# A change to a kernel

A Trainium2 kernel in raw Bass. Each change is traced through the code before it is run; then its result is given, and at the end why.

## The inputs

The reference program's inputs, by name, type and shape:

~~~text
x: float32 [4, 256, 256]
ctx_512: float32 [4, 256, 64]
L0_attn_Wv: float32 [256, 256]
L0_attn_Wg: float32 [256, 256]
L0_attn_bg: float32 [256]
L0_attn_Wq: float32 [256, 256]
L0_attn_bq: float32 [256]
L0_attn_Wo: float32 [256, 256]
L0_xattn_W_k: float32 [64, 64]
L0_xattn_b_k: float32 [64]
L0_xattn_ln_gamma: float32 [256]
L0_xattn_ln_beta: float32 [256]
L0_ffn_router_w: float32 [256, 8]
L0_ffn_gate_w: float32 [8, 256, 256]
L0_ffn_up_w: float32 [8, 256, 256]
L0_ffn_down_w: float32 [8, 256, 256]
L0_ffn_shared_gate_w: float32 [256, 256]
L0_ffn_shared_up_w: float32 [256, 256]
L0_ffn_shared_down_w: float32 [256, 256]
~~~

## The kernel

This version passes the check below. Parts that the changes do not touch are left out, as marked.

~~~python
from contextlib import ExitStack
import concourse.bass as bass
from concourse import mybir
from concourse.alu_op_type import AluOpType as ALU
ACT = mybir.ActivationFunctionType
AX = mybir.AxisListType
F32 = mybir.dt.float32
F32R = mybir.dt.float32r
BF16 = mybir.dt.bfloat16
U32 = mybir.dt.uint32
I32 = mybir.dt.int32
P = 128
LN_EPS = 1e-5
SIM_EPS = 1e-6
DECAY = 0.95
PE_ORDER = """
# ... lines 17 to 26 stand in the diff
    gate_tanh:0 norm1:1 query_tanh:0 turned1_hi:1 weight_hi:3 norm1:2 kv_bias:0 query_tanh:1
    turned1_hi:2 kv_bias:1 weight_hi:4 gate_tanh:1 turned2:0 turned_kv:0 weight_hi:5 weight_hi:6
# ... lines 29 to 38 stand in the diff
    stats1:0 norm1:0 weight_lo:0 weight_lo:1 turned1_lo:0 stats1:1 weight_lo:2 stats1:2 turned1_lo:1
# ... lines 40 to 48 stand in the diff
    rstd1:0 rstd1:1 rstd1:2 weight_lo:3 rstd1:3 sim_eps:0 weight_lo:4 weight_lo:5 weight_lo:6
    centre:0 sim_rstd:0 weight_lo:7 sim_eps:1 centre:1 weight_lo:8 weight_lo:9 sim_rstd:1 centre:2
    weight_lo:10 weight_lo:11 weight_lo:12 sim_eps:2 rstd3:0 sim_rstd:2 weight_lo:13 row_meta:0
    sim_eps:3 scatter:0 sim_rstd:3 centre:3 rstd3:1 weight_lo:14 row_meta:1 scatter:1 rstd3:2
    row_meta:2 scatter:2 rstd3:3 row_meta:3 weight_lo:15 scatter:3 weight_lo:16 weight_lo:17
    weight_lo:18 weight_lo:19 weight_lo:20
""".split()
def steps_of(order):
    for item in order:
        name, _, n = item.partition(":")
        yield name, int(n)
def decoder_kernel(nc, x, ctx_in, Wv, Wg, bg, Wq, bq, Wo, W_k, b_k, gamma, beta,
                   router_w, gate_w, up_w, down_w, sh_gate_w, sh_up_w, sh_down_w, out):
    B, S, D = x.shape
    C = ctx_in.shape[2]
    E = router_w.shape[1]
    KT = D // P
    TB = S // P
    NT = B * TB
    N = B * S
# ... lines 69 to 84 left out
    with ExitStack() as ctx:
        def sb(name, shape, dt=F32):
            return ctx.enter_context(nc.sbuf_tensor(name, shape, dt))
        def bank(name):
            return ctx.enter_context(nc.psum_tensor(name, [P, 512], F32))
        def sem(name):
            return ctx.enter_context(nc.semaphore(name))
        res = sb("res", [P, NT, D])
        xs = sb("xs", [P, NT, W])
        xn1 = sb("xn1", [P, 2, TB, D])
        hrow = sb("hrow", [P, 2, TB, D])
        xT1_hi = sb("xT1_hi", [P, 2, KT, S], F32R)
        xT1_lo = sb("xT1_lo", [P, 2, KT, S], F32R)
        xT2 = sb("xT2", [P, 2, KT, S])
        xT3_hi = sb("xT3_hi", [P, 2, KT, S], F32R)
        xT3_lo = sb("xT3_lo", [P, 2, KT, S], F32R)
# ... lines 101 to 108 stand in the diff
        dn = sb("dn", [P, E, KT, D])
        kvT_all = sb("kvT_all", [C, B, S])
        kv_rows = sb("kv_rows", [P, B, KT, C])
        mixT = sb("mixT", [C, 2, S])
        kv_sum = sb("kv_sum", [C, B])
        kv_mean = sb("kv_mean", [C, B])
        stage = sb("stage", [P, RING, KT, D])
        tg = sb("tg", [P, KT, S])
        tq = sb("tq", [P, 2, KT, S])
        z = sb("z", [P, TB, S])
        ez = sb("ez", [P, TB, S])
        hs = xn1
        ctx_nat = ez[:, :, :].rearrange("p i (t c) -> p (i t) c", c=C)
        wk_nat = sb("wk_nat", [C, C])
        wkT = sb("wkT", [C, C])
        bk = sb("bk", [C, 1])
        hb = sb("hb", [P, 2, KT])
        gam = sb("gam", [P, S])
        bet = sb("bet", [P, S])
        decay = sb("decay", [P, S])
        pad = sb("pad", [P, W])
        ident = sb("ident", [P, P])
        below = sb("below", [P, P], BF16)
# ... lines 132 to 139 stand in the diff
        io_s = sb("io_s", [1, NS])
        bn = sb("bn", [P, 4, B, TB, 6])
        mv = sb("mv", [P, 4, B, TB, 2])
        vareps = sb("vareps", [P, 4, B, TB])
        rstd = sb("rstd", [P, 4, B, TB])
        shift = sb("shift", [P, 4, B, TB])
        eps_row = sb("eps_row", [P, B, TB])
        nmax = sb("nmax", [P, B, TB])
        ssum = sb("ssum", [P, B, TB])
        rsum = sb("rsum", [P, B, TB])
        mx = sb("mx", [P, B, TB])
        sct = sb("sct", [P, B, TB])
        score = sb("score", [P, B, TB])
        ssq = sb("ssq", [P, B, TB])
        half_r2 = sb("half_r2", [P, B, TB])
        minus_m = sb("minus_m", [P, B, TB])
# ... lines 156 to 165 left out
        cmp_s = sb("cmp_s", [1, NS, E])
        preceding = sb("preceding", [1, NS])
        tr_f = sb("tr_f", [1, NS])
        te = sb("te", [1, NS], I32)
        tr = sb("tr", [1, NS], I32)
        cnt = sb("cnt", [1, E], I32)
        tid = sb("tid", [P, NS], U32)
        xg = xs
        xgT_hi, xgT_lo = xT1_hi[:, :, :, 0:P], xT1_lo[:, :, :, 0:P]
# ... lines 175 to 185 stand in the diff
        spare = 2 * TB * E
        def ps_row(n):
            nonlocal spare
            spare += n
            return bT[0:1, spare - n:spare]
        ntile, tile_s, te_f, offset = ps_row(E), ps_row(NS), ps_row(NS), ps_row(NS)
        psX, psH, psGU, psY = [psT, psS], [psU, psM], [bG, bQ], [psV, psO]
        x_in = [sem(f"x_in{b}") for b in range(B)]
        small_in = {n: sem(f"{n}_in") for n in ("wk", "ctx", "bk", "bias", "wo", "gamma", "beta", "rw", "shd", "dn")}
        stage_in = [sem(f"stage_in{r}") for r in range(RING)]
        unit_hi, proj_lo, unit_lo = sem("unit_hi"), sem("proj_lo"), sem("unit_lo")
        ident_raw, ident_made, below_raw, consts_made = sem("ident_raw"), sem("ident_made"), sem("below_raw"), sem("consts_made")
        dve_consts, rows_raw, rows_ready, pad_made = sem("dve_consts"), sem("rows_raw"), sem("rows_ready"), sem("pad_made")
        half_bias, rw_split = sem("half_bias"), sem("rw_split")
        KINDS = LN1, LN2, SIM, LN3 = range(4)
        bn_raw, stats, eps_added, rstd_made, negated, shift_made = ([sem(f"{n}{kind}") for kind in KINDS] for n in
                                                           ("bn_raw", "stats", "eps_added", "rstd_made", "negated", "shift_made"))
        names = ("xn1_made", "t1_done", "xT1_hi_made", "xT1_lo_made", "g_done", "q_done", "v_done",
                 "tg_made", "tq_made", "stored", "scanned", "loaded", "o_done",
                 "x2_made", "t2_done", "xT2_made", "mix_done", "mixT_made", "sim_done", "scaled",
                 "z_made", "exp_made", "rsum_made", "centred", "x3_made", "squared",
                 "t3_done", "xT3_hi_made", "xT3_lo_made", "lg_done",
                 "minus_made", "mean_made", "mx_made", "sct_made", "score_made", "scale_made", "meta_made", "half_r2_made", "cand_made", "idx_made", "onehot_made",
                 "rank_done", "row_made", "row_picked", "dest_summed", "dest_made",
                 "shared_done", "th_made", "ht_made", "h_made", "hs_done", "hs_made", "sd_done", "base_made")
        sm = {n: sem(n) for n in names}
        wk_t, wkT_made = sem("wk_t"), sem("wkT_made")
        ctx_t, ctxT_made, kv_done, kvT_made = ([sem(f"{n}{h}") for h in range(2)]
                                               for n in ("ctx_t", "ctxT_made", "kv_done", "kvT_made"))
        kv_rows_done, kv_rows_made = sem("kv_rows_done"), sem("kv_rows_made")
        kv_mean_made, kv_centred, eps_row_made = sem("kv_mean_made"), [sem(f"kv_centred{h}") for h in range(2)], sem("eps_row_made")
# ... lines 217 to 228 left out
        units += [(rows(w), shw_hi[:, :, i * D:(i + 1) * D], shw_lo[:, :, i * D:(i + 1) * D]) for i, w in enumerate((sh_gate_w, sh_up_w))]
# ... lines 230 to 232 left out
        SHARED_LO = 2
        def f32(ap):
            return ap.bitcast(F32)
        def ctxT(b):
            return xs[0:C, b, 0:S]
        def kvT(b):
            return kvT_all[:, b, :]
# ... lines 240 to 245 left out
        block = ctx.enter_context(nc.Block())
        @block.sync
        def _(sp):
            def load_x(b):
                sp.dma_start(res[:, b * TB:(b + 1) * TB, :], x[b].rearrange("(t p) d -> p t d", p=P)).then_inc(x_in[b], 16)
            def load_unit(n):
                if n >= RING:
# ... lines 253 to 256 left out
                    else:
                        sp.wait_ge(unit_lo, old - PROJ + 1)
# ... lines 259 to 265 left out
            load("ctx", ctx_nat, ctx_in.rearrange("b (t p) c -> p (b t) c", p=P))
            load("wk", wk_nat[:, :], W_k)
            load("bias", hb[:, 0, :], bg.rearrange("(m p) -> p m", p=P), True)
            load("bias", hb[:, 1, :], bq.rearrange("(m p) -> p m", p=P), True)
            load("bk", bk[:, :], b_k.rearrange("(p o) -> p o", o=1))
# ... lines 271 to 274 left out
            load("gamma", gam[:, :], gamma.unsqueeze(0).to_broadcast([P, S]))
            load("beta", bet[:, :], beta.unsqueeze(0).to_broadcast([P, S]))
            load("rw", rw[:, :, :], router_w.rearrange("(k p) e -> p k e", p=P))
# ... lines 278 to 287 left out
            def store_base(b):
                sp.wait_ge(sm["base_made"], (b + 1) * TB)
                sp.dma_start(out_rows[b * S:(b + 1) * S, :].rearrange("(t p) d -> p t d", p=P),
# ... lines 291 to 293 left out
            def first_rows(s, n):
                _, values = nc.values_load_multi_w_load_instructions(
                    tr[0:1, bass.ds(s, n)], engines=[mybir.EngineType.SP], min_val=0, max_val=E * REGION,
                    skip_runtime_bounds_check_because="slot_table's rows start a tile of a region or the padding behind them")
# ... lines 298 to 307 left out
            for b in range(B):
# ... lines 309 to 321 left out
        def _(pool):
            g = nc.gpsimd
            g.memset(ident[:, :], 0.0).then_inc(ident_raw, 1)
            g.memset(expo[:, :], -0.5).then_inc(ident_raw, 1)
            pool.wait_ge(ident_raw, 2)
            g.affine_select(out=ident[:, :], in_=ident[:, :], compare_op=ALU.not_equal, fill=1.0, base=0,
# ... lines 328 to 339 left out
            def sim_eps(b):
                pool.wait_ge(stats[LN2], b + 1)
                g.tensor_scalar(eps_row[:, b, :], mv[:, LN2, b, :, 1], SIM_EPS / SIM_SCALE ** 2, LN_EPS * SIM_EPS / SIM_SCALE ** 2,
                                ALU.mult, ALU.add).then_inc(eps_row_made, 1)
            def rsqrt(kind, b):
                pool.wait_ge(stats[kind], b + 1)
                if kind == SIM:
                    pool.wait_ge(eps_row_made, b + 1)
                    g.tensor_tensor(vareps[:, kind, b, :], mv[:, kind, b, :, 1], eps_row[:, b, :], ALU.add).then_inc(eps_added[kind], 1)
                else:
                    g.tensor_scalar(vareps[:, kind, b, :], mv[:, kind, b, :, 1], LN_EPS, None, ALU.add).then_inc(eps_added[kind], 1)
                if kind != SIM and (kind, b) != (LN1, 0):
                    g.tensor_scalar(shift[:, kind, b, :], mv[:, kind, b, :, 0], -1.0, None, ALU.mult).then_inc(negated[kind], 1)
                pool.wait_ge(eps_added[kind], b + 1)
                g.tensor_tensor(rstd[:, kind, b, :], vareps[:, kind, b, :], expo[:, :], ALU.pow).then_inc(rstd_made[kind], 1)
                if kind != SIM and (kind, b) != (LN1, 0):
                    pool.wait_ge(negated[kind], b + 1 if kind != LN1 else b)
                    pool.wait_ge(rstd_made[kind], b + 1)
                    g.tensor_tensor(shift[:, kind, b, :], shift[:, kind, b, :], rstd[:, kind, b, :],
                                    ALU.mult).then_inc(shift_made[kind], 1)
            def centre(b):
# ... lines 361 to 363 left out
                g.tensor_scalar(minus_m[:, b, :], mv[:, LN2, b, :, 0], -1.0, -1.0 / S, ALU.mult, ALU.add).then_inc(sm["minus_made"], 1)
                for i in range(TB):
                    last = g.tensor_scalar(xs[:, b * TB + i, D + 3:D + 4], mv[:, LN2, b, i, 0:1], 1.0 / S, None, ALU.add)
                last.then_inc(sm["mean_made"], 1)
            def rstd3(b):
                pool.wait_ge(sm["squared"], (b + 1) * TB)
                g.tensor_scalar(vareps[:, LN3, b, :], ssq[:, b, :], 4.0 / D, 4.0 * LN_EPS, ALU.mult, ALU.add).then_inc(eps_added[LN3], 1)
                pool.wait_ge(eps_added[LN3], b + 1)
                g.tensor_tensor(rstd[:, LN3, b, :], vareps[:, LN3, b, :], expo[:, :], ALU.pow).then_inc(rstd_made[LN3], 1)
                pool.wait_ge(rstd_made[LN3], b + 1)
                g.tensor_tensor(half_r2[:, b, :], rstd[:, LN3, b, :], rstd[:, LN3, b, :], ALU.mult).then_inc(sm["half_r2_made"], 1)
            def row_meta(b):
                tiles = slice(b * TB, (b + 1) * TB)
                pool.wait_ge(sm["sct_made"], b + 1)
                pool.wait_ge(rstd_made[LN3], b + 1)
                g.tensor_scalar(score[:, b, :], sct[:, b, :], 0.5, 0.5, ALU.mult, ALU.add).then_inc(sm["score_made"], 1)
                pool.wait_ge(sm["score_made"], b + 1)
                pool.wait_ge(rows_ready, 1)
                g.tensor_tensor(xs[:, tiles, D + 1], score[:, b, :], rstd[:, LN3, b, :], ALU.mult).then_inc(sm["scale_made"], 1)
                pool.wait_ge(sm["scale_made"], b + 1)
                g.tensor_tensor(xs[:, tiles, D + 2], xs[:, tiles, D + 1], xs[:, tiles, D + 1], ALU.mult).then_inc(sm["meta_made"], 1)
# ... lines 385 to 391 left out
            def weight_lo(n):
                pool.wait_ge(unit_hi, n + 1)
                g.tensor_tensor(units[n][2], stage[:, n % RING], f32(units[n][1]), ALU.subtract).then_inc(unit_lo, 1)
# ... lines 395 to 401 left out
            def add_rows(s):
                pool.wait_ge(tid_made, s + 1)
                pool.wait_ge(y_made, s + 1)
                g.indirect_dma_start(out_rows, bass.IndirectOffsetOnAxis(tid[:, s:s + 1], 0), ry[:, s % TILE_RING, :], None,
                                     bounds_check=N - 1, oob_is_err=False, compute_op=ALU.add).then_inc(added[s % TILE_RING], 16)
            pool.wait_ge(base_out, 16 * B)
# ... lines 408 to 412 left out
        def _(act):
            a = nc.scalar
            def normalise(kind, b, dst, made):
                act.wait_ge(shift_made[kind], b + 1 if kind != LN1 else b)
                for i in range(TB):
                    last = a.activation(dst[:, i, :], res[:, b * TB + i, :], ACT.Identity, bias=shift[:, kind, b, i:i + 1],
                                        scale=rstd[:, kind, b, i:i + 1])
# ... lines 420 to 426 left out
            def centred(b):
                act.wait_ge(sm["minus_made"], b + 1)
                act.wait_ge(sm["x2_made"], (b + 1) * TB)
# ... lines 430 to 432 left out
                for i in range(TB):
                    last = a.activation(xs[:, b * TB + i, 0:D], res[:, b * TB + i, :], ACT.Identity, bias=minus_m[:, b, i:i + 1])
                last.then_inc(sm["centred"], 1)
            def squares(b):
# ... lines 437 to 441 left out
            def weight_hi(n):
                act.wait_ge(stage_in[n % RING], 16 * (n // RING + 1))
                a.copy(units[n][1], stage[:, n % RING]).then_inc(unit_hi, 1)
            def turned_wk(_):
                act.wait_ge(wk_t, 1)
                a.copy(wkT[:, :], bM[0:C, 0:C]).then_inc(wkT_made, 1)
            def turned_ctx(h):
                act.wait_ge(ctx_t[h], 1)
                if h == 0:
                    act.wait_ge(rows_ready, 1)
                a.copy(xs[0:C, 2 * h:2 * h + 2, 0:S], (psO, psS)[h][0:C]).then_inc(ctxT_made[h], 1)
            def kv_bias(h):
# ... lines 454 to 460 stand in the diff
                act.wait_ge(kv_rows_done, 1)
                a.copy(kv_rows[:, :, :, :], ps_kv).then_inc(kv_rows_made, 1)
            def mixed(b):
                act.wait_ge(sm["mix_done"], b + 1)
                if b >= 2:
                    act.wait_ge(sm["sim_done"], b - 1)
                a.copy(mixT[:, b % 2, :], bU[0:C, 0:S]).then_inc(sm["mixT_made"], 1)
            def turned1_hi(b):
                act.wait_ge(sm["t1_done"], b + 1)
# ... lines 470 to 473 left out
                a.copy(xT1_hi[:, b % 2], psT).then_inc(sm["xT1_hi_made"], 1)
            def halve_biases():
                act.wait_ge(small_in["bias"], 32)
                a.mul(hb[:, :, :], hb[:, :, :], 0.5).then_inc(half_bias, 1)
                act.wait_ge(half_bias, 1)
            def gate_tanh(b):
# ... lines 480 to 482 left out
                for m in range(KT):
                    last = a.activation(tg[:, m, :], psG[:, m, :], ACT.Tanh, bias=hb[:, 0, m:m + 1], scale=0.5)
                last.then_inc(sm["tg_made"], 1)
            def query_tanh(b):
# ... lines 487 to 489 left out
                for m in range(KT):
                    last = a.activation(tq[:, b % 2, m, :], psQ[:, m, :], ACT.Tanh, bias=hb[:, 1, m:m + 1], scale=0.5)
                last.then_inc(sm["tq_made"], 1)
            def turned2(b):
# ... lines 494 to 496 left out
                a.copy(xT2[:, b % 2], psU).then_inc(sm["xT2_made"], 1)
            def softmax_exp(b):
                act.wait_ge(sm["z_made"], b + 1)
                if b >= 1:
                    act.wait_ge(sm["x3_made"], b * TB)
                for i in range(TB):
                    last = a.activation(ez[:, i, :], z[:, i, :], ACT.Exp, bias=nmax[:, b, i:i + 1],
                                        scale=-1.0, accum_out=ssum[:, b, i:i + 1])
                last.then_inc(sm["exp_made"], 1)
            def turned3_hi(b):
# ... lines 507 to 513 stand in the diff
                act.wait_ge(rstd_made[LN3], b + 1)
                for i in range(TB):
                    last = a.activation(sct[:, b, i:i + 1], mx[:, b, i:i + 1], ACT.Tanh, scale=rstd[:, LN3, b, i:i + 1])
                last.then_inc(sm["sct_made"], 1)
            def shared_tanh(b):
# ... lines 519 to 533 stand in the diff
                     "turned3_hi": turned3_hi, "score_tanh": score_tanh,
                     "shared_tanh": shared_tanh, "shared_turned": shared_turned}
            halved = False
            for name, n in steps_of(ACT_ORDER):
                if name in ("gate_tanh", "query_tanh") and not halved:
                    halve_biases()
                    halved = True
                if (name, n) == ("shared_tanh", B - 1):
                    act.wait_ge(pad_made, 1)
# ... lines 543 to 545 left out
            def rows_hi(s, r, reused):
# ... lines 547 to 549 left out
                a.copy(xgT_hi[:, r], psX[r][:, :, 0:P]).then_inc(xg_hi_made, 1)
            def tile_tanh(s, r, reused):
# ... lines 552 to 555 left out
                a.activation(rh[:, r, :], psGU[r][:, 0:D], ACT.Tanh, scale=meta[:, s, 0:1]).then_inc(rth_made, 1)
            def hidden_copy(s, r, reused):
# ... lines 558 to 560 left out
                a.copy(hT[:, r], psH[r][:, :, 0:P]).then_inc(hT_made, 1)
            def result(s, r, q, n):
# ... lines 563 to 565 left out
                a.activation(ry[:, q, :], psY[r][:, 0, :], ACT.Identity, bias=meta[:, s, 2:3], scale=meta[:, s, 1:2]).then_inc(y_made, 1)
# ... lines 567 to 582 left out
        def _(dve):
# ... lines 584 to 602 left out
            def norm1(b):
                dve.wait_ge(rstd_made[LN1], b + 1)
                for i in range(TB):
                    last = v.tensor_scalar(xn1[:, b % 2, i, :], res[:, b * TB + i, :], mv[:, LN1, b, i, 0:1],
                                           rstd[:, LN1, b, i:i + 1], ALU.subtract, ALU.mult)
                last.then_inc(sm["xn1_made"], 1)
            def weight_lo(n):
                dve.wait_ge(unit_hi, n + 1)
                v.tensor_tensor(units[n][2], stage[:, n % RING], f32(units[n][1]), ALU.subtract).then_inc(proj_lo, 1)
            def turned1_lo(b):
                dve.wait_ge(sm["xT1_hi_made"], b + 1)
                v.tensor_tensor(xT1_lo[:, b % 2], psT, f32(xT1_hi[:, b % 2]), ALU.subtract).then_inc(sm["xT1_lo_made"], 1)
            def turned3_lo(b):
                dve.wait_ge(sm["xT3_hi_made"], b + 1)
                v.tensor_tensor(xT3_lo[:, b % 2], psM, f32(xT3_hi[:, b % 2]), ALU.subtract).then_inc(sm["xT3_lo_made"], 1)
            def memory(b):
                q = tq[:, b % 2]
                dve.wait_ge(sm["tg_made"], b + 1)
                dve.wait_ge(sm["v_done"], b + 1)
                for m in range(KT):
                    v.scalar_tensor_tensor(psV[:, m, :], tg[:, m, :], 1.0, psV[:, m, :], ALU.add, ALU.mult).then_inc(sm["stored"], 1)
                for m in range(KT):
                    dve.wait_ge(sm["stored"], b * KT + m + 1)
                    v.tensor_tensor_scan(psV[:, m, :], decay[:, :], psV[:, m, :], 0.0, ALU.mult, ALU.add).then_inc(sm["scanned"], 1)
                dve.wait_ge(sm["tq_made"], b + 1)
                for m in range(KT):
                    dve.wait_ge(sm["scanned"], b * KT + m + 1)
                    last = v.scalar_tensor_tensor(q[:, m, :], q[:, m, :], 1.0, psV[:, m, :], ALU.add, ALU.mult)
                last.then_inc(sm["loaded"], 1)
            def residual2(b):
                dve.wait_ge(sm["o_done"], b + 1)
                for i in range(TB):
                    t = b * TB + i
                    v.scalar_tensor_tensor(res[:, t, :], psO[:, i, :], MEM_SCALE, res[:, t, :], ALU.mult, ALU.add).then_inc(sm["x2_made"], 1)
                statistics(LN2, b, lambda i: res[:, b * TB + i, :], "x2_made")
            def sim_stats(b):
                dve.wait_ge(sm["sim_done"], b + 1)
                statistics(SIM, b, lambda i: psS[:, i, :])
            def centre_kv(h):
# ... lines 642 to 649 stand in the diff
                    dve.wait_ge(small_in["gamma"], 16)
                    dve.wait_ge(small_in["beta"], 16)
                dve.wait_ge(rstd_made[SIM], b + 1)
                for i in range(TB):
                    last = v.scalar_tensor_tensor(psS[:, i, :], psS[:, i, :], rstd[:, SIM, b, i:i + 1], gam[:, :],
                                                  ALU.mult, ALU.mult)
                last.then_inc(sm["scaled"], 1)
                dve.wait_ge(sm["scaled"], b + 1)
                if b >= 1:
                    dve.wait_ge(sm["exp_made"], b)
                for i in range(TB):
                    last = v.tensor_tensor_reduce(z[:, i, :], psS[:, i, :], bet[:, :], -1.0, LARGE, ALU.add, ALU.min,
                                                  nmax[:, b, i:i + 1])
                last.then_inc(sm["z_made"], 1)
            def residual3(b):
# ... lines 665 to 667 left out
                dve.wait_ge(sm["centred"], b + 1)
                for i in range(TB):
                    t = b * TB + i
                    v.scalar_tensor_tensor(xs[:, t, 0:D], ez[:, i, :], rsum[:, b, i:i + 1], xs[:, t, 0:D],
                                           ALU.mult, ALU.add).then_inc(sm["x3_made"], 1)
            def route(b):
                n = b + 1
                dve.wait_ge(sm["lg_done"], n)
                v.tensor_reduce(mx[:, b, :], ps_lg, AX.X, ALU.max).then_inc(sm["mx_made"], 1)
                dve.wait_ge(sm["mx_made"], n)
                dve.wait_ge(consts_made, 1)
                for i in range(TB):
                    last = v.scalar_tensor_tensor(ps_lg[:, i, :], ps_lg[:, i, :], mx[:, b, i:i + 1], io_e8[:, i, :], ALU.is_equal, ALU.mult)
                last.then_inc(sm["cand_made"], 1)
                dve.wait_ge(sm["cand_made"], n)
                v.tensor_reduce(idx[:, :], ps_lg, AX.X, ALU.min).then_inc(sm["idx_made"], 1)
                dve.wait_ge(sm["idx_made"], n)
                v.tensor_tensor(onehot[:, b * TB:(b + 1) * TB, :], ps_lg, idx[:, :].unsqueeze(2).to_broadcast([P, TB, E]),
                                ALU.is_equal).then_inc(sm["onehot_made"], 1)
            def destination(b):
# ... lines 688 to 690 left out
                if b == B - 1:
                    v.tensor_copy(cnt[:, :], ps_count[0:1, :]).then_inc(counts_made, 1)
                v.tensor_tensor(ps_rank, ps_rank, io_reg[:, :, :], ALU.add).then_inc(sm["row_made"], 1)
                dve.wait_ge(sm["row_made"], n)
                v.tensor_tensor(row_e[:, :, :], ps_rank, onehot[:, tiles, :], ALU.mult).then_inc(sm["row_picked"], 1)
                dve.wait_ge(sm["row_picked"], n)
                v.tensor_reduce(dest_f[:, tiles], row_e[:, :, :], AX.X, ALU.add).then_inc(sm["dest_summed"], 1)
                dve.wait_ge(sm["dest_summed"], n)
                v.tensor_copy(dest[:, tiles], dest_f[:, tiles]).then_inc(sm["dest_made"], 1)
            def slot_table(_):
                step = [0]
                dve.wait_ge(sm["rank_done"], B)
# ... lines 703 to 707 left out
                link(v.tensor_reduce(ntile, cmp_k[:, :, :], AX.X, ALU.add))
                link(v.tensor_tensor_scan(incl[:, :], one_e[:, :], ntile, 0.0, ALU.mult, ALU.add))
                link(v.tensor_scalar(tile_s, io_s[:, :], incl[:, E - 1:E], None, ALU.min))
                link(v.tensor_tensor(cmp_s[:, :, :], tile_s.unsqueeze(2).to_broadcast([1, NS, E]),
                                     incl[:, :].unsqueeze(1).to_broadcast([1, NS, E]), ALU.is_ge))
                link(v.tensor_reduce(te_f, cmp_s[:, :, :], AX.X, ALU.add))
                link(v.tensor_tensor(cmp_s[:, :, :], cmp_s[:, :, :], ntile.unsqueeze(1).to_broadcast([1, NS, E]), ALU.mult))
                link(v.tensor_reduce(preceding[:, :], cmp_s[:, :, :], AX.X, ALU.add))
                link(v.tensor_tensor(offset, tile_s, preceding[:, :], ALU.subtract))
                link(v.tensor_scalar(tr_f[:, :], offset, float(P), None, ALU.mult))
                v.tensor_scalar(te[:, :], te_f, E - 1.0, None, ALU.min)
                v.scalar_tensor_tensor(tr[:, :], te_f, float(REGION), tr_f[:, :], ALU.mult, ALU.add).then_inc(table_made, 1)
            def shared_hidden(b):
# ... lines 721 to 730 stand in the diff
                for i in range(TB):
                    t = b * TB + i
                    v.scalar_tensor_tensor(res[:, t, :], psV[:, i, :], half_r2[:, b, i:i + 1], xs[:, t, 0:D],
# ... lines 734 to 742 stand in the diff
                     "turned3_lo": turned3_lo, "route": route, "destination": destination, "slot_table": slot_table,
                     "shared_hidden": shared_hidden, "shared_add": shared_add}
            for name, n in steps_of(DVE_ORDER):
                steps[name](n)
                if (name, n) == ("memory", 0):
                    split_router()
            def hidden(s, r):
                dve.wait_ge(rth_made, s + 1)
                v.scalar_tensor_tensor(rh[:, r, :], rh[:, r, :], 1.0, psGU[r][:, 0:D], ALU.add, ALU.mult).then_inc(rt_made, 1)
                dve.wait_ge(rt_made, s + 1)
                v.scalar_tensor_tensor(rh[:, r, :], rh[:, r, :], 2.0, psGU[r][:, D:2 * D], ALU.mult, ALU.mult).then_inc(rh_made, 1)
            def rows_lo(s, r, q):
                dve.wait_ge(xg_hi_made, s + 1)
                v.tensor_tensor(xgT_lo[:, r], psX[r][:, :, 0:P], f32(xgT_hi[:, r]), ALU.subtract).then_inc(xg_lo_made, 1)
# ... lines 757 to 777 left out
        def _(pe):
            T = nc.tensor
            def product(out_ap, pairs):
                terms = [(a, c) for a, _, c, _ in pairs] + [(b, c) for _, b, c, _ in pairs] + [(a, d) for a, _, _, d in pairs]
                for i, (l, r) in enumerate(terms):
                    last = T.matmul(out_ap, l, r, start=(i == 0), stop=(i == len(terms) - 1))
                return last
            def turn(ps, rows_of, done):
                for i in range(TB):
                    for k in range(KT):
                        last = T.transpose(ps[:, k, i * P:(i + 1) * P], rows_of[:, i, k * P:(k + 1) * P], ident[:, :])
                last.then_inc(sm[done], 1)
            def turn1(b):
                if b == 0:
                    pe.wait_ge(ident_made, 1)
                pe.wait_ge(sm["xn1_made"], b + 1)
                if b >= 1:
                    pe.wait_ge(sm["xT1_lo_made"], b)
                turn(psT, xn1[:, b % 2], "t1_done")
# ... lines 797 to 812 stand in the diff
                pe.wait_ge(sm["xT1_hi_made"], b + 1)
                pe.wait_ge(sm["xT1_lo_made"], b + 1)
                if b >= 1:
                    pe.wait_ge(sm[read], b)
                for m in range(KT):
                    last = product(ps[:, m, :], [(gqv_hi[:, w, k, m * P:(m + 1) * P], gqv_lo[:, w, k, m * P:(m + 1) * P],
                                                  xT1_hi[:, b % 2, k, :], xT1_lo[:, b % 2, k, :]) for k in range(KT)])
                last.then_inc(sm[done], 1)
            def turn_wk(_):
                pe.wait_ge(small_in["wk"], 16)
                pe.wait_ge(ident_made, 1)
                T.transpose(bM[0:C, 0:C], wk_nat[:, :], ident[0:C, 0:C]).then_inc(wk_t, 1)
            def turn_ctx(h):
                pe.wait_ge(small_in["ctx"], 16)
                pe.wait_ge(ident_made, 1)
                for t in range(NT // 2):
                    last = T.transpose((bO, bS)[h][0:C, t * P:(t + 1) * P], ctx_nat[:, h * (NT // 2) + t, :], ident[:, :])
                last.then_inc(ctx_t[h], 1)
            def kv(h):
                pe.wait_ge(ctxT_made[h], 1)
                pe.wait_ge(wkT_made, 1)
                for i in range(2):
                    last = T.matmul((psU, psM)[h][0:C, i, :], wkT[:, :], ctxT(2 * h + i), start=True, stop=True)
                last.then_inc(kv_done[h], 1)
            def turn_kv(_):
                pe.wait_ge(kv_centred[0], 1)
                pe.wait_ge(kv_centred[1], 1)
                pe.wait_ge(ctxT_made[1], 1)
                for b in range(B):
                    for k in range(KT):
                        last = T.transpose(ps_kv[:, b, k, :], kvT(b)[:, k * P:(k + 1) * P], ident[0:C, 0:C])
                last.then_inc(kv_rows_done, 1)
            def recall(b):
# ... lines 846 to 849 left out
                else:
                    pe.wait_ge(sm["x2_made"], b * TB)
                for i in range(TB):
                    for m in range(KT):
                        last = T.matmul(psO[:, i, :], tq[:, b % 2, m, i * P:(i + 1) * P], wo[:, m, :],
                                        start=(m == 0), stop=(m == KT - 1))
                last.then_inc(sm["o_done"], 1)
            def context_mix(b):
                pe.wait_ge(kv_rows_made, 1)
                pe.wait_ge(sm["xT2_made"], b + 1)
                for k in range(KT):
                    last = T.matmul(bU[0:C, 0:S], kv_rows[:, b, k, :], xT2[:, b % 2, k, :], start=(k == 0), stop=(k == KT - 1))
                last.then_inc(sm["mix_done"], 1)
            def similarity(b):
                pe.wait_ge(sm["mixT_made"], b + 1)
                if b == 0:
                    pe.wait_ge(kv_rows_made, 1)
                else:
                    pe.wait_ge(sm["z_made"], b)
# ... lines 869 to 881 stand in the diff
                pe.wait_ge(dve_consts, 2)
                pe.wait_ge(sm["onehot_made"], b + 1)
                if b == 0:
                    pe.wait_ge(sm["xT1_lo_made"], B)
                else:
                    pe.wait_ge(sm["row_picked"], b)
                first = b * TB
                T.matmul(ps_rank, below[:, :], onehot[:, first:first + TB, :], start=True, stop=False)
                for t in range(first):
                    T.matmul(ps_rank, ones[:, :], onehot[:, t, :].unsqueeze(1).to_broadcast([P, TB, E]), start=False, stop=False)
                for i in range(1, TB):
                    for t in range(first, first + i):
                        last = T.matmul(ps_rank[:, i, :], ones[:, :], onehot[:, t, :], start=False, stop=True)
                if b == B - 1:
# ... lines 896 to 922 stand in the diff
                pe.wait_ge(sm["hs_made"], b + 1)
                pe.wait_ge(sm["loaded"], B)
                if b >= 1:
                    pe.wait_ge(sm["base_made"], b * TB)
                for i in range(TB):
                    for k in range(KT):
                        last = T.matmul(psV[:, i, :], hs[:, b % 2, k, i * P:(i + 1) * P], shd[:, k, :],
                                        start=(k == 0), stop=(k == KT - 1))
                last.then_inc(sm["sd_done"], 1)
            steps = {"turn1": turn1, "turn2": turn2, "turn3": turn3, "turn_wk": turn_wk, "turn_ctx": turn_ctx,
                     "kv": kv, "turn_kv": turn_kv, "context_mix": context_mix, "recall": recall, "similarity": similarity,
# ... lines 934 to 941 stand in the diff
            def rows_turn(s, r, q, loads, reused):
                pe.wait_ge(xg_in[q], loads * 16)
                if reused:
                    pe.wait_ge(xg_lo_made, s - 1)
                for k in range(KT):
                    last = T.transpose(psX[r][:, k, 0:P], xg[:, q, k * P:(k + 1) * P], ident[:, :])
                last.then_inc(tx_done, 1)
            def experts(first, n):
                _, values = nc.values_load_multi_w_load_instructions(
                    te[0:1, bass.ds(first, n)], engines=[mybir.EngineType.PE], min_val=0, max_val=E - 1,
                    skip_runtime_bounds_check_because="slot_table counts experts up from 0 and clamps to E - 1")
                return values
            def gate_up(s, r, e, reused):
# ... lines 955 to 957 left out
                product(psGU[r][:, :], [(xgT_hi[:, r, k, :], xgT_lo[:, r, k, :], gu_hi[:, e, k, :], gu_lo[:, e, k, :])
                                        for k in range(KT)]).then_inc(gu_done, 1)
            def hidden_turn(s, r, reused):
# ... lines 961 to 963 left out
                for k in range(KT):
                    last = T.transpose(psH[r][:, k, 0:P], rh[:, r, k * P:(k + 1) * P], ident[:, :])
                last.then_inc(th_done, 1)
            def down(s, r, e, reused):
# ... lines 968 to 970 left out
                for k in range(KT):
                    last = T.matmul(psY[r][:, 0, :], hT[:, r, k, :], dn[:, e, k, :], start=(k == 0), stop=(k == KT - 1))
# ... lines 973 to 975 left out
            pe.wait_ge(unit_lo, len(units) - PROJ)
# ... lines 977 to 979 left out
            pe.wait_ge(sm["h_made"], B * TB)
# ... lines 981 to 983 left out
            pe.wait_ge(sm["base_made"], B * TB)
# ... lines 985 to 1015 left out
~~~

## The check

Each version is built for the chip and then run in the instruction-level simulator with its race detector on. The run must end, and the outputs must be finite and agree with the reference within bounds. A version can fail by a data race, a semaphore race, a deadlock, NaN or inf, wrong values, a read of memory that it has not written, or a refusal by the build. The simulator fills memory that was never written with NaN and refuses most reads of bytes that still belong to an earlier tile.

## Change 1, to the kernel above

~~~diff
--- before.py
+++ after.py
@@ -17,10 +17,10 @@
     turn1:0 turn_ctx:0 turn_ctx:1 turn_wk:0 gate:0 query:0 value:0 turn1:1 kv:0 kv:1 query:1 turn1:2
     gate:1 recall:0 value:1 turn2:0 turn_kv:0 query:2 context_mix:0 recall:1 similarity:0 turn2:1
     turn1:3 gate:2 value:2 context_mix:1 query:3 similarity:1 recall:2 gate:3 turn2:2 value:3
-    turn3:0 context_mix:2 similarity:2 recall:3 router:0 turn2:3 context_mix:3 rank:0 turn3:1
-    similarity:3 router:1 shared_gu:0 rank:1 turn3:2 shared_turn:0 shared_gu:1 router:2
-    shared_down:0 rank:2 turn3:3 shared_gu:2 router:3 shared_turn:1 rank:3 shared_down:1
-    shared_turn:2 shared_gu:3 shared_down:2 shared_turn:3 shared_down:3
+    turn3:0 context_mix:2 similarity:2 recall:3 shared_up:0 shared_gate:0 turn2:3 context_mix:3
+    rank:0 turn3:1 similarity:3 shared_up:1 shared_gate:1 rank:1 turn3:2 shared_turn:0 shared_up:2
+    shared_gate:2 shared_down:0 rank:2 turn3:3 shared_up:3 shared_gate:3 shared_turn:1 rank:3
+    shared_down:1 shared_turn:2 shared_down:2 shared_turn:3 shared_down:3
 """.split()
 ACT_ORDER = """
     weight_hi:0 weight_hi:1 turned1_hi:0 weight_hi:2 turned_wk:0 turned_ctx:0 turned_ctx:1
@@ -29,10 +29,10 @@
     weight_hi:7 norm1:3 mixed:0 weight_hi:8 centred:0 query_tanh:2 turned1_hi:3 turned2:1
     gate_tanh:2 softmax_exp:0 mixed:1 centred:1 query_tanh:3 weight_hi:9 weight_hi:10 gate_tanh:3
     weight_hi:11 turned2:2 weight_hi:12 turned3_hi:0 mixed:2 softmax_exp:1 squares:0 weight_hi:13
-    squares:1 turned2:3 weight_hi:14 score_tanh:0 centred:2 mixed:3 turned3_hi:1 softmax_exp:2
-    weight_hi:15 shared_tanh:0 centred:3 turned3_hi:2 score_tanh:1 shared_turned:0 softmax_exp:3
-    shared_tanh:1 squares:2 weight_hi:16 turned3_hi:3 score_tanh:2 squares:3 weight_hi:17
-    shared_tanh:2 shared_turned:1 score_tanh:3 shared_turned:2 shared_tanh:3 weight_hi:18
+    shared_tanh:0 squares:1 turned2:3 weight_hi:14 score_tanh:0 centred:2 mixed:3 turned3_hi:1
+    softmax_exp:2 weight_hi:15 centred:3 turned3_hi:2 score_tanh:1 shared_turned:0 softmax_exp:3
+    shared_tanh:1 squares:2 weight_hi:16 turned3_hi:3 score_tanh:2 shared_tanh:2 squares:3
+    weight_hi:17 shared_turned:1 score_tanh:3 shared_turned:2 shared_tanh:3 weight_hi:18
     weight_hi:19 weight_hi:20 shared_turned:3
 """.split()
 DVE_ORDER = """
@@ -40,9 +40,9 @@
     stats1:3 memory:0 turned1_lo:2 centre_kv:0 centre_kv:1 residual2:0 memory:1 residual2:1
     sim_stats:0 turned1_lo:3 sim_scale:0 memory:2 residual3:0 sim_stats:1 residual2:2 sim_scale:1
     memory:3 turned3_lo:0 residual3:1 sim_stats:2 residual2:3 route:0 sim_scale:2 destination:0
-    turned3_lo:1 residual3:2 sim_stats:3 route:1 shared_hidden:0 sim_scale:3 destination:1
-    turned3_lo:2 residual3:3 route:2 shared_hidden:1 destination:2 turned3_lo:3 shared_add:0 route:3
-    shared_hidden:2 destination:3 slot_table:3 shared_add:1 shared_hidden:3 shared_add:2
+    turned3_lo:1 residual3:2 sim_stats:3 shared_hidden:0 route:1 sim_scale:3 destination:1
+    turned3_lo:2 residual3:3 shared_hidden:1 route:2 destination:2 turned3_lo:3 shared_add:0
+    shared_hidden:2 route:3 destination:3 slot_table:3 shared_add:1 shared_hidden:3 shared_add:2
     shared_add:3
 """.split()
 POOL_ORDER = """
@@ -101,8 +101,8 @@
         gqv_hi = sb("gqv_hi", [P, PROJ, KT, D], F32R)
         gqv_lo = sb("gqv_lo", [P, PROJ, KT, D], F32R)
         wo = sb("wo", [P, KT, D])
-        shw_hi = sb("shw_hi", [P, KT, 2 * D], F32R)
-        shw_lo = sb("shw_lo", [P, KT, 2 * D], F32R)
+        shw_hi = sb("shw_hi", [P, KT, 2 * D + E], F32R)
+        shw_lo = sb("shw_lo", [P, KT, 2 * D + E], F32R)
         shd = sb("shd", [P, KT, D])
         gu_hi = sb("gu_hi", [P, E, KT, 2 * D], F32R)
         gu_lo = sb("gu_lo", [P, E, KT, 2 * D], F32R)
@@ -132,8 +132,6 @@
         ones = sb("ones", [P, P], BF16)
         expo = sb("expo", [P, TB])
         rw = sb("rw", [P, KT, E])
-        rw_hi = sb("rw_hi", [P, KT, E], F32R)
-        rw_lo = sb("rw_lo", [P, KT, E], F32R)
         io_e8 = sb("io_e8", [P, TB, E])
         io_reg = sb("io_reg", [P, TB, E])
         io_k = sb("io_k", [P, E, NT])
@@ -175,11 +173,13 @@
         hT = xT2[:, :, :, 0:P]
         rh = tg
         ry = tq[:, :, :, :].rearrange("p b k s -> p (b k) s")
-        bT, bU, bG, bQ, bV, bO, bS, bM = [bank(n) for n in ("bT", "bU", "bG", "bQ", "bV", "bO", "bS", "bM")]
+        pair = ctx.enter_context(nc.psum_tensor("bG", [P, 2 * 512], F32))
+        bG, bQ = pair[:, 0:512], pair[:, 512:1024]
+        bT, bU, bV, bO, bS, bM = [bank(n) for n in ("bT", "bU", "bV", "bO", "bS", "bM")]
         def halves(b):
             return b[:, :].rearrange("p (k n) -> p k n", k=2)
         psT, psU, psG, psQ, psV, psO, psS, psM = [halves(b) for b in (bT, bU, bG, bQ, bV, bO, bS, bM)]
-        ps_lg = bM[:, S:S + TB * E].rearrange("p (t e) -> p t e", e=E)
+        ps_lg = pair[:, :].rearrange("p (t n) -> p t n", t=TB)[:, :, D:D + E]
         ps_rank = bT[:, 0:TB * E].rearrange("p (t e) -> p t e", e=E)
         ps_count = bT[:, TB * E:TB * E + E]
         ps_kv = bS[:, :].rearrange("p (b k c) -> p b k c", b=B, c=C)
@@ -454,7 +454,7 @@
                 act.wait_ge(kv_done[h], 1)
                 act.wait_ge(small_in["bk"], 16)
                 for i in range(2):
-                    last = a.activation(kvT(2 * h + i), (psU, psM)[h][0:C, i, :], ACT.Identity, bias=bk[:, :],
+                    last = a.activation((psU, psM)[h][0:C, i, :], (psU, psM)[h][0:C, i, :], ACT.Identity, bias=bk[:, :],
                                         accum_out=kv_sum[:, 2 * h + i:2 * h + i + 1])
                 last.then_inc(kvT_made[h], 1)
             def turned_kv(_):
@@ -507,7 +507,7 @@
                 act.wait_ge(sm["t3_done"], b + 1)
                 if b >= 2:
                     act.wait_ge(sm["lg_done"], b - 1)
-                    act.wait_ge(sm["shared_done"], (b - 1) * TB)
+                    act.wait_ge(sm["shared_done"], b - 1)
                 a.copy(xT3_hi[:, b % 2], psM).then_inc(sm["xT3_hi_made"], 1)
             def score_tanh(b):
                 act.wait_ge(sm["mx_made"], b + 1)
@@ -519,15 +519,16 @@
                 act.wait_ge(rstd_made[LN3], b + 1)
                 if b >= 2:
                     act.wait_ge(sm["hs_done"], b - 1)
-                for i in range(TB):
-                    act.wait_ge(sm["shared_done"], b * TB + i + 1)
-                    a.activation(hrow[:, b % 2, i, :], psGU[i][:, 0:D], ACT.Tanh,
-                                 scale=rstd[:, LN3, b, i:i + 1]).then_inc(sm["th_made"], 1)
+                act.wait_ge(sm["shared_done"], b + 1)
+                for i in range(TB):
+                    last = a.activation(hrow[:, b % 2, i, :], psO[:, i, :], ACT.Tanh,
+                                        scale=rstd[:, LN3, b, i:i + 1])
+                last.then_inc(sm["th_made"], 1)
             def shared_turned(b):
                 act.wait_ge(sm["hs_done"], b + 1)
                 if b >= 2:
                     act.wait_ge(sm["sd_done"], b - 1)
-                a.copy(hs[:, b % 2], psO).then_inc(sm["hs_made"], 1)
+                a.copy(hs[:, b % 2], psU).then_inc(sm["hs_made"], 1)
             steps = {"norm1": norm1, "centred": centred, "squares": squares, "weight_hi": weight_hi, "turned_wk": turned_wk, "turned_ctx": turned_ctx, "kv_bias": kv_bias,
                      "turned_kv": turned_kv, "mixed": mixed, "turned1_hi": turned1_hi, "gate_tanh": gate_tanh,
                      "query_tanh": query_tanh, "turned2": turned2, "softmax_exp": softmax_exp,
@@ -642,8 +643,9 @@
                 dve.wait_ge(kvT_made[h], 1)
                 v.tensor_scalar(kv_mean[:, 2 * h:2 * h + 2], kv_sum[:, 2 * h:2 * h + 2], 1.0 / S, None, ALU.mult).then_inc(kv_mean_made, 1)
                 dve.wait_ge(kv_mean_made, h + 1)
-                for c in (2 * h, 2 * h + 1):
-                    last = v.tensor_scalar(kvT(c), kvT(c), kv_mean[:, c:c + 1], None, ALU.subtract)
+                for i in range(2):
+                    c = 2 * h + i
+                    last = v.tensor_scalar(kvT(c), (psU, psM)[h][0:C, i, :], kv_mean[:, c:c + 1], None, ALU.subtract)
                 last.then_inc(kv_centred[h], 1)
             def sim_scale(b):
                 if b == 0:
@@ -721,10 +723,10 @@
                 for i in range(TB):
                     n = b * TB + i + 1
                     h = hrow[:, b % 2, i, :]
-                    dve.wait_ge(sm["th_made"], n)
-                    v.scalar_tensor_tensor(h, h, 1.0, psGU[i][:, 0:D], ALU.add, ALU.mult).then_inc(sm["ht_made"], 1)
+                    dve.wait_ge(sm["th_made"], b + 1)
+                    v.scalar_tensor_tensor(h, h, 1.0, psO[:, i, :], ALU.add, ALU.mult).then_inc(sm["ht_made"], 1)
                     dve.wait_ge(sm["ht_made"], n)
-                    v.scalar_tensor_tensor(h, h, 2.0, psGU[i][:, D:2 * D], ALU.mult, ALU.mult).then_inc(sm["h_made"], 1)
+                    v.scalar_tensor_tensor(h, h, 2.0, psGU[i][:, 0:D], ALU.mult, ALU.mult).then_inc(sm["h_made"], 1)
             def shared_add(b):
                 dve.wait_ge(sm["sd_done"], b + 1)
                 dve.wait_ge(sm["half_r2_made"], b + 1)
@@ -734,9 +736,9 @@
                                            ALU.mult, ALU.add).then_inc(sm["base_made"], 1)
             def split_router():
                 dve.wait_ge(small_in["rw"], 16)
-                v.tensor_copy(rw_hi[:, :, :], rw[:, :, :]).then_inc(rw_split, 1)
+                v.tensor_copy(shw_hi[:, :, 2 * D:2 * D + E], rw[:, :, :]).then_inc(rw_split, 1)
                 dve.wait_ge(rw_split, 1)
-                v.tensor_tensor(rw_lo[:, :, :], rw[:, :, :], f32(rw_hi[:, :, :]), ALU.subtract).then_inc(rw_split, 1)
+                v.tensor_tensor(shw_lo[:, :, 2 * D:2 * D + E], rw[:, :, :], f32(shw_hi[:, :, 2 * D:2 * D + E]), ALU.subtract).then_inc(rw_split, 1)
             steps = {"stats1": stats1, "norm1": norm1, "weight_lo": weight_lo, "turned1_lo": turned1_lo,
                      "memory": memory, "residual2": residual2, "sim_stats": sim_stats,
                      "centre_kv": centre_kv, "sim_scale": sim_scale, "residual3": residual3,
@@ -797,16 +799,16 @@
             def turn2(b):
                 pe.wait_ge(sm["x2_made"], (b + 1) * TB)
                 if b == 0:
-                    pe.wait_ge(kvT_made[0], 1)
+                    pe.wait_ge(kv_centred[0], 1)
                 else:
                     pe.wait_ge(sm["mixT_made"], b)
                 turn(psU, res[:, b * TB:(b + 1) * TB, :], "t2_done")
             def turn3(b):
                 pe.wait_ge(sm["x3_made"], (b + 1) * TB)
                 if b == 0:
-                    pe.wait_ge(kvT_made[1], 1)
+                    pe.wait_ge(kv_centred[1], 1)
                 else:
-                    pe.wait_ge(sm["onehot_made"], b)
+                    pe.wait_ge(sm["xT3_lo_made"], b)
                 turn(psM, xs[:, b * TB:(b + 1) * TB, 0:D], "t3_done")
             def project(b, w, ps, done, read):
                 pe.wait_ge(proj_lo, w + 1)
@@ -869,13 +871,20 @@
                 for i in range(TB):
                     last = T.matmul(psS[:, i, :], mixT[:, b % 2, i * P:(i + 1) * P], kvT(b), start=True, stop=True)
                 last.then_inc(sm["sim_done"], 1)
-            def router(b):
+            def shared_up(b):
+                pe.wait_ge(unit_lo, SHARED_LO)
                 pe.wait_ge(rw_split, 2)
                 pe.wait_ge(sm["xT3_hi_made"], b + 1)
                 pe.wait_ge(sm["xT3_lo_made"], b + 1)
-                for i in range(TB):
-                    last = product(ps_lg[:, i, :], [(xT3_hi[:, b % 2, k, i * P:(i + 1) * P], xT3_lo[:, b % 2, k, i * P:(i + 1) * P],
-                                                     rw_hi[:, k, :], rw_lo[:, k, :]) for k in range(KT)])
+                if b == 0:
+                    pe.wait_ge(sm["tg_made"], B)
+                    pe.wait_ge(sm["tq_made"], B)
+                else:
+                    pe.wait_ge(sm["onehot_made"], b)
+                    pe.wait_ge(sm["h_made"], b * TB)
+                for i in range(TB):
+                    last = product(psGU[i][:, 0:D + E], [(xT3_hi[:, b % 2, k, i * P:(i + 1) * P], xT3_lo[:, b % 2, k, i * P:(i + 1) * P],
+                                                          shw_hi[:, k, D:2 * D + E], shw_lo[:, k, D:2 * D + E]) for k in range(KT)])
                 last.then_inc(sm["lg_done"], 1)
             def rank(b):
                 pe.wait_ge(consts_made, 1)
@@ -896,27 +905,27 @@
                     for t in range(NT):
                         last = T.matmul(ps_count, ones[:, :], onehot[:, t, :], start=(t == 0), stop=(t == NT - 1))
                 last.then_inc(sm["rank_done"], 1)
-            def shared_gu(b):
+            def shared_gate(b):
                 pe.wait_ge(unit_lo, SHARED_LO)
                 pe.wait_ge(sm["xT3_hi_made"], b + 1)
                 pe.wait_ge(sm["xT3_lo_made"], b + 1)
                 if b == 0:
-                    pe.wait_ge(sm["tg_made"], B)
-                    pe.wait_ge(sm["tq_made"], B)
-                for i in range(TB):
-                    if b >= 1:
-                        pe.wait_ge(sm["h_made"], (b - 1) * TB + i + 1)
-                    product(psGU[i][:, :], [(xT3_hi[:, b % 2, k, i * P:(i + 1) * P], xT3_lo[:, b % 2, k, i * P:(i + 1) * P],
-                                             shw_hi[:, k, :], shw_lo[:, k, :]) for k in range(KT)]).then_inc(sm["shared_done"], 1)
+                    pe.wait_ge(sm["x2_made"], B * TB)
+                else:
+                    pe.wait_ge(sm["ht_made"], b * TB)
+                for i in range(TB):
+                    last = product(psO[:, i, :], [(xT3_hi[:, b % 2, k, i * P:(i + 1) * P], xT3_lo[:, b % 2, k, i * P:(i + 1) * P],
+                                                   shw_hi[:, k, 0:D], shw_lo[:, k, 0:D]) for k in range(KT)])
+                last.then_inc(sm["shared_done"], 1)
             def shared_turn(b):
                 pe.wait_ge(sm["h_made"], (b + 1) * TB)
                 if b == 0:
-                    pe.wait_ge(sm["x2_made"], B * TB)
+                    pe.wait_ge(sm["mixT_made"], B)
                 else:
                     pe.wait_ge(sm["hs_made"], b)
                 for i in range(TB):
                     for k in range(KT):
-                        last = T.transpose(psO[:, k, i * P:(i + 1) * P], hrow[:, b % 2, i, k * P:(k + 1) * P], ident[:, :])
+                        last = T.transpose(psU[:, k, i * P:(i + 1) * P], hrow[:, b % 2, i, k * P:(k + 1) * P], ident[:, :])
                 last.then_inc(sm["hs_done"], 1)
             def shared_down(b):
                 pe.wait_ge(small_in["shd"], 16)
@@ -934,8 +943,8 @@
                      "gate": lambda b: project(b, 0, psG, "g_done", "tg_made"),
                      "query": lambda b: project(b, 1, psQ, "q_done", "tq_made"),
                      "value": lambda b: project(b, 2, psV, "v_done", "loaded"),
-                     "router": router, "rank": rank,
-                     "shared_gu": shared_gu, "shared_turn": shared_turn,
+                     "rank": rank,
+                     "shared_up": shared_up, "shared_gate": shared_gate, "shared_turn": shared_turn,
                      "shared_down": shared_down}
             for name, n in steps_of(PE_ORDER):
                 steps[name](n)
~~~

### Trace

1. The diff, in order.
 - PE_ORDER: `router` and `shared_gu` give way to `shared_up` and `shared_gate`. ACT_ORDER moves `shared_tanh:0` and `shared_tanh:2` earlier. DVE_ORDER puts `shared_hidden:0,1,2` before `route:1,2,3`.
 - `shw_hi`/`shw_lo` grow by E columns; `rw_hi`/`rw_lo` go.
 - `pair` holds bG and bQ as two banks; `ps_lg` moves from bM to columns D:D+E of both.
 - `kv_bias` writes back into psU/psM; `centre_kv` reads there and writes `kvT`.
 - `shared_done` and `th_made` now count 1 per batch. Tanh reads psO, `shared_turned` reads psU.
 - `shared_hidden`: gate from psO, up from psGU[i][:, 0:D].
 - `split_router` writes the tail columns of shw.
 - `turn2`, `turn3`, `shared_turn` and the shared steps get new waits.

2. Shapes. `ps_kv` and the two-way halves fit KT = TB = 2, D = S = 256, B = 4. `pair` is 4 KiB per partition, two banks, and six more banks make 8. Does a matmul cross a bank? `psGU[i][:, 0:D + E]` starts at a bank edge, and is D+E columns, well below 512 for the E of this kernel (TB*E columns formerly fitted in half of bM). `ps_lg` views `pair` with t = 2, n = 512, columns D:D+E, exactly the router tail of each product. VectorE may read two banks in one instruction, as the Trainium skill's advanced details say of TRN2. The SBUF change cancels: two tensors of KT*E go, two of KT*E extra come.

3. Operand meaning. The unit list writes gate at 0:D and up at D:2D of shw. `shared_gate` uses 0:D into psO; `shared_up` uses D:2D+E, so up lands in 0:D and logits in D:D+E. The hidden value is (tanh+1)*psO, then 2*h*psGU[0:D]. That is the former formula with the buffers swapped.

4. Who writes the weights before the read? Columns 0:2D: `unit_lo >= 2` covers pool `weight_lo:3` and `:4`, each behind its `unit_hi`. The tail: `tensor_copy` then subtraction under the same name, each incrementing `rw_split`; `shared_up` waits for 2. `shared_gate` does not read the tail. ScalarE and VectorE write disjoint columns. Closed.

5. The kv path. `kv(h)` fills psU or psM; `kv_bias` waits `kv_done[h]`, works in place in fp32 (a legal 4-byte PSUM write), and gives the sum. `centre_kv` waits `kvT_made[h]`, then subtracts the mean into `kvT(c)`. Can PE overwrite the bank early? `turn2(0)` waits `kv_centred[0]`, `turn3(0)` waits `kv_centred[1]`. First reads of `kvT`: `turn_kv` waits both. `similarity` waits `kv_rows_made`, which follows from it. DVE runs `centre_kv:0,1` before `residual2:0`, whose `x2_made` turn2:0 needs anyway, so no cycle.

6. bM afterwards. `turn3(b)` waits `xT3_lo_made >= b`; that subtraction waits for the ScalarE copy of the same psM, so both readers are done. Logits no longer sit there.

7. bG and bQ. `shared_up(0)` waits `tg_made` 4 and `tq_made` 4, the last readers. `shared_up(b)` waits `onehot_made >= b` (last `ps_lg` read) and `h_made >= 2b` (last up read). In between only DVE touches these banks: ScalarE tanh has moved to psO. Does `shared_hidden(b)` know that up is written? It waits `th_made >= b+1`, which follows `shared_done`, after `shared_up` on PE. The Trainium skill's TensorE page says that matmuls complete in program order. For route, `lg_done` is direct.

8. bO. `shared_gate(0)` waits `x2_made >= 8`, so all `residual2` reads of psO are done. For b = 1 it waits `ht_made >= 2`; each of these follows `th_made >= 1`, which is incremented by the second tanh. So ScalarE and DVE are both off the bank. DVE starts only after both tanhs, so no ScalarE/VectorE bank collision. Two `start` groups in psO run one after the other, so clearing bits harms no open group.

9. bU. `shared_turn(0)` waits `mixT_made >= 4`; `mixed:3` is the last read of bU, and turned2:3 comes before it on ACT and feeds context_mix:3. Later batches wait `hs_made >= b`. `shared_turned(b)` reads psU after `hs_done`.

10. Buffer reuse. `turned3_hi(2)` needs `lg_done >= 1` and `shared_done >= 1`: both PE readers of xT3[0]. For b = 3 both need 2. The new per-batch count agrees with the new increments. hrow at b = 2 waits `hs_done >= 1`; at b = 3, 2.

11. Deadlock, batch 0. ACT stops at `shared_tanh:0` for `shared_done` 1 and rstd3:0. `shared_gate:0` needs `x2_made` 8, from `residual2:3`, behind `residual3:1` and `sim_stats:2`. Those need `softmax_exp:1`, `centred:1` and `mixed:2`, all ahead of `shared_tanh:0` on ACT. `rstd3:0` needs `squares:0`, also ahead. `shared_up:0` needs `turned3_lo:0`, ahead of residual3:1. It closes.

12. Middle trips. `shared_up:1` waits `h_made` 2: `shared_hidden:0` now stands before `route:1`, and its predecessors `residual3:2` and `sim_stats:3` need `softmax_exp:2` and `similarity:3`. The latter is before `shared_up:1` on PE. `shared_up:2` waits `h_made` 4 and `xT3_lo_made` 3: DVE `turned3_lo:2`, `residual3:3`, `shared_hidden:1` need ACT `turned3_hi:2`, `softmax_exp:3`, `shared_tanh:1`. Before these, ACT has `shared_turned:0`, fed by `shared_turn:0`, which PE issues before `shared_up:2`. `score_tanh:1` needs route:1, fed by shared_up:1. Closed.

13. Last trips. `shared_up:3` waits `h_made` 6. `shared_hidden:2` needs `th_made` 3; `shared_tanh:2` now precedes `shared_turned:1`, whose `hs_done` 2 comes only after `shared_gate:3`. In the old place, after weight_hi:17 but still before shared_turned:1, it would serve too. Its rstd3:2 needs `squares:2`, earlier on ACT. `shared_add:0` needs `shared_down:0`, before shared_up:3. Then `rank:3` feeds `slot_table`; `shared_add:1` gives `base_made` 4 for `shared_down:2`; `shared_tanh:3` needs `hs_done` 2 and `shared_done` 4, and `shared_hidden:3` gives `h_made` 8 to `shared_turn:3`. `shared_add:2` follows for `shared_down:3`. No cycle.

14. Tile phase. psH[0] is psU: PE has waited `hs_made` 4 in `shared_down:3`. psY[1] is psO: `h_made` 8 in `shared_turn:3` follows the last `ht_made`. psGU: `onehot_made` 4 in `rank:3` plus `h_made` 8. psH[1] is psM: `xT3_lo_made` 4 was waited.

15. The body of `squares` (lines 437 to 441) is left out, so its scratch output cannot be checked against the moved tanhs. The left-out start of the tile phase cannot be searched for old counts of `shared_done` or `th_made` either. No printed line shows such a wait.

16. Nothing found leads to a fault. The riskiest new access is `shared_up(b)` overwriting the banks that hold both logits and up products; `pe.wait_ge(sm["onehot_made"], b)` with `pe.wait_ge(sm["h_made"], b * TB)` closes it, and the DVE order makes both reachable. The forecast is a pass, with the unseen lines as the remaining risk.

Verdict before the run: it passes the check (chance of passing: 86 in 100).

### Result

The version passed the check.

## Why change 1 passed

A near version deadlocked:

~~~text
DeadlockException: Deadlock detected!
simulate(): machine quiescent with 32 timeline(s) still parked — deadlock:
  core 0 I-1314: parked on SemWait { wait: SyncWait { sync_type: semaphore, id: 186, ant_name: Some("lg_done"), wait_mode: sem_ge_imm, wait_value: Some(2), wait_reg: None }, receive_overhead_ns: 7 }
  core 0 I-132: parked on SemWait { wait: SyncWait { sync_type: semaphore, id: 228, ant_name: Some("counts_made"), wait_mode: sem_ge_imm, wait_value: Some(1), wait_reg: None }, receive_overhead_ns: 0 }
[cut]
~~~

From that version to this one (the hunks that bear on the fault; 3 others are left out):

~~~diff
--- before.py
+++ after.py
@@ -18,8 +18,8 @@
     gate:1 recall:0 value:1 turn2:0 turn_kv:0 query:2 context_mix:0 recall:1 similarity:0 turn2:1
     turn1:3 gate:2 value:2 context_mix:1 query:3 similarity:1 recall:2 gate:3 turn2:2 value:3
-    turn3:0 context_mix:2 similarity:2 recall:3 shared_up:0 turn2:3 context_mix:3 rank:0 turn3:1
-    similarity:3 shared_up:1 shared_gate:0 rank:1 turn3:2 shared_turn:0 shared_gate:1 shared_up:2
-    shared_down:0 rank:2 turn3:3 shared_gate:2 shared_up:3 shared_turn:1 rank:3 shared_down:1
-    shared_turn:2 shared_gate:3 shared_down:2 shared_turn:3 shared_down:3
+    turn3:0 context_mix:2 similarity:2 recall:3 shared_up:0 shared_gate:0 turn2:3 context_mix:3
+    rank:0 turn3:1 similarity:3 shared_up:1 shared_gate:1 rank:1 turn3:2 shared_turn:0 shared_up:2
+    shared_gate:2 shared_down:0 rank:2 turn3:3 shared_up:3 shared_gate:3 shared_turn:1 rank:3
+    shared_down:1 shared_turn:2 shared_down:2 shared_turn:3 shared_down:3
 """.split()
 ACT_ORDER = """
@@ -41,7 +41,7 @@
     sim_stats:0 turned1_lo:3 sim_scale:0 memory:2 residual3:0 sim_stats:1 residual2:2 sim_scale:1
     memory:3 turned3_lo:0 residual3:1 sim_stats:2 residual2:3 route:0 sim_scale:2 destination:0
-    turned3_lo:1 residual3:2 sim_stats:3 route:1 shared_hidden:0 sim_scale:3 destination:1
-    turned3_lo:2 residual3:3 route:2 shared_hidden:1 destination:2 turned3_lo:3 shared_add:0 route:3
-    shared_hidden:2 destination:3 slot_table:3 shared_add:1 shared_hidden:3 shared_add:2
+    turned3_lo:1 residual3:2 sim_stats:3 shared_hidden:0 route:1 sim_scale:3 destination:1
+    turned3_lo:2 residual3:3 shared_hidden:1 route:2 destination:2 turned3_lo:3 shared_add:0
+    shared_hidden:2 route:3 destination:3 slot_table:3 shared_add:1 shared_hidden:3 shared_add:2
     shared_add:3
 """.split()
~~~

The easiest thing to break was issue order. `shared_up(b)` waits `pe.wait_ge(sm["h_made"], b * TB)`, and gate sums now come from a separate step.

For b = 1 it needs `h_made` 2. That takes `shared_hidden:0`, then `th_made` 1, then `shared_done` 1, so `shared_gate:0` must precede `shared_up:1` on PE. `shared_hidden:0` must also precede `route:1` on DVE, since `route:1` waits `lg_done` 2. The passing orders give `shared_up:0 shared_gate:0` and `shared_hidden:0 route:1`.

The near version broke both. PE had `shared_up:1 shared_gate:0`, so the step stood before the gate product it needed. DVE had `route:1 shared_hidden:0`, so it waited for the logits of `shared_up:1`, which waited for `shared_hidden:0`. Either closes a cycle alone. The message's wait on `lg_done` 2 matches `route:1`; the `counts_made` wait is likely downstream. The rule comes from the code: an engine's list is walked in order, and a wait stops what is behind it.

A `th_made` counted per tile, as in the kernel before the change, would let DVE work on psO while ScalarE read its second half. That is a possible bank conflict (not run), apart from the deadlock; the printed hunks do not show how the near version counts it.

On a chip. No chip run of this version is shown, and a pass in the simulator leaves that open.

The trace in hindsight. The forecast was right. Steps 11 to 13 decided it, step 12 above all: it names `shared_hidden:0` before `route:1`, though it leaves unsaid that `shared_gate:0` precedes `shared_up:1`. Step 12 has one false phrase, "Before these, ACT has shared_turned:0": of the three named, `turned3_hi:2` stands ahead of `shared_turned:0`; only `softmax_exp:3` and `shared_tanh:1` follow it. The conclusion stands, since `shared_turn:0` precedes `shared_up:2` on PE. The recounted waits agree: `h_made` 2, 4, 6; `x2_made` 8; `base_made` 4. Step 8 rightly closes the psO collision by the single `th_made` increment. Step 15 rested on left-out lines; the pass settles, for the simulator only, its doubts about `squares` and stale counts.

To carry over. When one product is split into two steps on a hand-ordered engine, trace each reuse wait of the next batch back through all engines, and check that both the missing half and its consumer are issued before the waiting step. Where two engines read one bank, check that the semaphore counts the whole of the first engine's reads.
